# A change to a kernel

A Trainium2 kernel in raw Bass. Each change is traced through the code before it is run; then its result is given, and at the end why.

## The inputs

From the reference program:

~~~python
kernel_name = 'mk_gnn_resnorm_d1_gnn_r16_bf87d7'
_drawn_inputs = setup_inputs
def setup_inputs(seed: int=0):
    np.random.seed(seed)
    _w = jnp.asarray
    def _rec_inputs():
        import jax
        import jax.numpy as jnp
        _gk = jax.random.key(seed)
        x = 0.0002542 + 0.9999 * jax.random.normal(jax.random.fold_in(_gk, 1), (6250, 128), jnp.float32)
        src = jax.random.randint(jax.random.fold_in(_gk, 2), (100000,), 0, 6250, jnp.int32)
        dst = jnp.minimum((6250 * jax.random.uniform(jax.random.fold_in(_gk, 3), (100000,)) ** 2.0).astype(jnp.int32), 99999)
        _o = jnp.argsort(dst, stable=True)
        src = src[_o]
        dst = dst[_o]
        edge_type_4 = jax.random.randint(jax.random.fold_in(_gk, 12), (100000,), 0, 4, jnp.int32)
        return (x, src, dst, edge_type_4)
    x, src, dst, edge_type_4 = _rec_inputs()
    def _L0_gnn_setup():
        import jax, jax.numpy as jnp
        import numpy as np
        N_NODES = 6250
        N_EDGES = 40000
        D = 128
        N_REL = 4
        N_LAYERS = 3
        def _rgcn_conv(x, edge_index, edge_type, W, root, bias):
            src, dst = (edge_index[0], edge_index[1])
            x_src = x[src]
            out = x @ root + bias
            for r in range(N_REL):
                mask = (edge_type == r).astype(x.dtype)
                s = jax.ops.segment_sum(x_src * mask[:, None], dst, num_segments=N_NODES)
                c = jax.ops.segment_sum(mask, dst, num_segments=N_NODES)
                mean = s / jnp.maximum(c, 1.0)[:, None]
                out = out + mean @ W[r]
            return out
        key = jax.random.key(seed)
        k = jax.random.split(key, 6)
        edge_index = jax.random.randint(k[0], (2, N_EDGES), 0, N_NODES, dtype=jnp.int32)
        edge_type = jax.random.randint(k[1], (N_EDGES,), 0, N_REL, dtype=jnp.int32)
        x_init = jax.random.normal(k[2], (N_NODES, D), dtype=jnp.float32)
        scale = 1.0 / np.sqrt(D)
        weights = jax.random.normal(k[3], (N_LAYERS, N_REL, D, D), dtype=jnp.float32) * scale
        roots = jax.random.normal(k[4], (N_LAYERS, D, D), dtype=jnp.float32) * scale
        biases = jax.random.normal(k[5], (N_LAYERS, D), dtype=jnp.float32) * 0.01
        return {'edge_index': edge_index, 'edge_type': edge_type, 'x_init': x_init, 'weights': weights, 'roots': roots, 'biases': biases}
    _L0_gnn_all = _L0_gnn_setup()
    _L0_gnn_in = {k: v for k, v in _L0_gnn_all.items() if k in ('weights', 'roots', 'biases')}
    del _L0_gnn_all
    return {'x': x, 'src': src, 'dst': dst, 'edge_type_4': edge_type_4, 'L0_gnn_weights': _L0_gnn_in['weights'], 'L0_gnn_roots': _L0_gnn_in['roots'], 'L0_gnn_biases': _L0_gnn_in['biases']}
def setup_inputs(seed=0):
    import zlib
    import numpy as np
    out = dict(_drawn_inputs(seed))
    spreads = {}
    factors = {'L0_gnn_biases': 7.639}
    for name, (base, spread) in spreads.items():
        noise = np.random.default_rng([zlib.crc32(name.encode()), seed]).standard_normal(out[name].shape)
        drawn = base * np.exp(spread * noise) if base else spread * noise
        out[name] = jnp.asarray(drawn.astype(out[name].dtype))
    for name, factor in factors.items():
        out[name] = (out[name] * factor).astype(out[name].dtype)
    return out
~~~

## The kernel

This version passes the check below. Parts that the changes do not touch are left out, as marked.

~~~python
import itertools
import math
import numpy as np
import concourse.bass as bass
import concourse.mybir as mybir
from contextlib import ExitStack
F32 = mybir.dt.float32
I32 = mybir.dt.int32
U8 = mybir.dt.uint8
BF16 = mybir.dt.bfloat16
F16 = mybir.dt.float16
F32R = mybir.dt.float32r
# ... lines 13 to 15 left out
P = 128
D = 128
NR = 4
# ... lines 19 to 34 left out
class Plan:
    def __init__(self, N, E):
# ... lines 37 to 45 left out
        while len(self.win) < max(WINDOWS):
            h, w = g, len(self.win)
            while h + 1 < NG // 2 and node(h + 1) - node(g) <= SPAN and (w < DENSE or h < g + FOUR):
# ... lines 49 to 63 left out
        self.D = min(DENSE, len(self.win))
# ... lines 65 to 67 left out
        self.at, m = [], 0
        for (_, _, c), k in zip(self.win, self.parts):
            self.slot0.append(n)
            self.at.append(m)
# ... lines 72 to 87 left out
        assert P not in self.reaches
# ... lines 89 to 132 left out
def schedule(pl, R, first, spare):
# ... lines 134 to 137 left out
    def cost(li, it):
# ... lines 139 to 144 left out
            c, m = pl.win[it[1]][2], len(pl.pieces[it[2]])
            if it[1] in pl.built[li]:
                return m * (0.44 + 0.22 * c), 0.44 * m * c, 1.0 * m
            return m * 0.44, 0.0, 0.4 * m
        if it[0] == "T":
            return 0.3, 0.0, 0.0
        if it[0] in "BD":
            m, half = len(pl.duos[it[2]]), pl.shared[li]
            return (0.23 if it[0] == "B" else 0.46) * m, (0.45 if half else 0.36) * m, (0.3 if half else 0.44) * m
        return {"N": (0.0, 2.0, 0.0), "M": (0.0, 0.0, 0.0), "F": (0.0, 0.7, 0.0), "G": (0.9, 0.6, 0.0)}[it[0]]
    for li in range(NL):
        W, KH, sparse = pl.W[li], pl.KH[li], pl.sparse[li]
        NS = len(sparse)
        ntile = [min(4, pl.NT - 4 * g) for g in sparse]
        gather = GATHER[li > 0]
        start = START_PE if li == 0 else 0.0
        pe = dve = act = start
        pool = START_POOL if li == 0 else 0.0
        arrive, eaten, items = [], [], []
        dense = []
        bins = lambda w: [("P", w, g) for g in range(pl.win[w][0], pl.win[w][1])]
        xs = [("X", li, b) for b in range(NX)]
        if 0 in pl.binned[li]:
            for n, it in enumerate(bins(0)):
                dense.append(it)
                if n % 2 and xs:
                    dense.append(xs.pop(0))
            dense += xs + [("N", 0)]
        for w in range(pl.D, W):
            assert li
        for w in range(min(W, pl.D)):
            nxt = bins(w + 1) if w + 1 in pl.binned[li] else []
            many = len(nxt)
            for k in range(NPC):
                if li and w == 0 and k % 2 == 0:
                    dense.append(("X", li, k // 2))
                dense.append(("C", w, k))
                if k == 6 and w:
                    dense.append(("G", w - 1))
                while nxt and (many - len(nxt)) * (NPC - 6) < many * (k + 1):
                    dense.append(nxt.pop(0))
                if k == NPC - 4:
                    dense.append(("M", w))
                    if w + 1 in pl.binned[li]:
                        dense.append(("N", w + 1))
                if k == NPC - 2 and w + 1 == pl.D and w + 1 < W:
# ... lines 191 to 196 stand in the diff
            for k in range(ND):
                if k % 2 == 0 and k // 2 + 1 < len(pl.quads):
                    dense.append(("T", w, k // 2 + 1))
# ... lines 200 to 216 stand in the diff
        done, late = KH, list(range(KH))
        after = [min([c for c in range(1, W) if pl.need[pl.win[c][0]] > k], default=W) for k in late]
        ready, row_at = [], 0.0
        batch, batches, added = [], [], [0, 0]
        log = [(-1e9, 0)]
        if li == 0:
            items.append(("A", tuple(("Z", w) for w in pl.straight)))
        def summed(it):
            nonlocal batch
            if not batch and len(batches) > 1:
                flush()
            items.append(it)
            batch.append((it, pe))
            if len(batch) >= (BANK if NS - len(eaten) > LAST else 2):
                batches.append(batch)
                batch = []
        def flush():
            b = batches.pop(0)
            items.append(("A", tuple(it for it, _ in b)))
            for it, _ in b:
                added[it[0] == "G"] += 1
            log.append((pe, added[0]))
        def settled():
            m = 0
            while m < len(late) and (added[1] >= after[late[m]] if after[late[m]] < W else added[1] == W and full >= KH):
                m += 1
            return m
        def step_pool():
            nonlocal pool
            n = len(arrive)
            if n >= NS:
                return False
            before = n - R
            if li == 0:
                before = -1 if n < first else n - R
            if before >= len(eaten):
                return False
            pool = max(pool, eaten[before] if before >= 0 else 0.0) + ntile[n] * gather
            arrive.append(pool + land)
            return True
        while True:
            while pool <= pe + 2 and step_pool():
                pass
            while batches and batches[0][-1][1] + (LAG if NS - len(eaten) > LAST else LAG / 4) < pe:
                flush()
            if len(eaten) == NS and not dense:
# ... lines 263 to 265 left out
                while batches:
# ... lines 267 to 269 left out
            closing = n >= NS - 2 and not dense
            if closing and n == NS - 2 and (batch or batches):
# ... lines 272 to 274 left out
                while batches:
# ... lines 276 to 279 left out
            nx = dense[0] if dense else None
            x_done = not any(it[0] == "X" for it in dense)
            over = n == NS and not dense
            more = li < NL - 1 and x_done and (done < full or settled())
            if closing and n == NS - 2 and li < NL - 1 and (ready or more):
                if more and len(ready) < 3:
                    k = done if done < full else late.pop(0)
# ... lines 287 to 289 left out
                else:
                    items.append(("E", ready.pop(0)[0]))
# ... lines 292 to 296 left out
            elif over and li < NL - 1 and not ready and more:
                ks = [late.pop(0) if done + j >= full else done + j for j in range(min(2, full - done + len(late)))]
# ... lines 299 to 305 left out
            elif ready and (pe >= max(ready[0][1] + EASE, row_at + ROWS) or (over and (len(ready) > 2 or not more))):
                items.append(("E", ready.pop(0)[0]))
# ... lines 308 to 310 left out
            elif more and len(ready) < 3:
                k = done if done < full else late.pop(0)
# ... lines 313 to 324 left out
            elif nx and (free or nx[0] != "G") and (nx[0] != "C" or li or n >= min(spare, NS)) and (n == NS or (nx[0] == "X" and not li) or due <= pe):
                dense.pop(0)
# ... lines 327 to 330 left out
                if nx[0] == "F" and nx[1] + 1 < min(W, pl.D) and not pl.second[li][nx[1]] and not pl.second[li][nx[1] + 1]:
# ... lines 332 to 336 left out
            elif n < NS or dense:
# ... lines 338 to 353 left out
def rgcn_kernel(nc, x, src, dst, typ, weights, roots, biases, c_ident, c_iota, c_tri, c_col, c_need,
# ... lines 355 to 357 left out
    NP, NG, NT, NB, NSL, TH = pl.NP, pl.NG, pl.NT, pl.NB, pl.NSL, pl.TH
    NT4 = NP * 8
    NW = NB * P + P
    NK = NR * N
    R = 9
    NS = 6
# ... lines 364 to 369 left out
    TB = 3
# ... lines 371 to 388 left out
    DN, NKB, NQD, ND = pl.D, pl.NK, len(pl.quads), len(pl.duos)
# ... lines 390 to 406 left out
    t_of, lasts = {}, []
# ... lines 408 to 410 left out
    for li, items in enumerate(layers):
        for n, it in enumerate(items):
# ... lines 413 to 420 left out
            elif it[0] == "C" and it[1] in pl.built[li]:
                for i in pl.pieces[it[2]]:
                    t_of[li, it, i] = len(t_uses)
                    ta += 1
                    t_uses.append(("s_tA", ta))
            elif it[0] == "T":
                t_of[li, it] = len(t_uses)
# ... lines 428 to 431 left out
            elif it[0] == "B":
                t_of[li, it] = len(t_uses)
                duo_no[li, it[1], it[2]] = len(duo_no)
                t_uses.append(("s_gv", len(duo_no)))
            elif it[0] in "EY":
                t_of[li, ("E", it[1])] = len(t_uses)
                ny += 1
                t_uses.append(("s_yev", NB + ny))
            elif it[0] == "L":
                t_of[li, it] = len(t_uses)
# ... lines 442 to 448 left out
        last = [n for n, g in enumerate(pl.sparse[li]) if pl.need[g] <= k]
        return acc_of[li, ("S", last[-1])] if last else acc_of[li, ("Z", pl.straight[-1])]
    y_no = {(0, k): k for k in range(NB)}
    for li, items in enumerate(layers):
        for it in items:
# ... lines 454 to 456 left out
    for li, items in enumerate(layers):
        for it in items:
# ... lines 459 to 465 left out
    f_no = {(li, ("F", w)): wbase[li] + w for li in range(NL) for w in range(pl.W[li])}
    pairs, first_of, of_block, last_of = [], {}, {}, {}
    for li, it in ((li, it) for li, items in enumerate(layers) for it in items):
# ... lines 469 to 482 left out
    with ctx:
        sb = lambda name, shape, dt=F32: ctx.enter_context(nc.sbuf_tensor(name, shape, dt))
# ... lines 485 to 498 left out
        for n, (li, g) in enumerate(sgroups):
# ... lines 500 to 507 left out
        run3 = lambda z: z.rearrange("p (a c) -> p a c", a=3)
        odd_f, odd_h = sb("odd_f", [P, sum(c + 4 for c in pl.reaches)]), sb("odd_h", [P, sum(NR * c + 4 for c in pl.strides)], F16)
        key_at = [sum(NR * c + 4 for c in pl.strides[:j]) for j in range(len(pl.strides))]
        keys_of = {c: rows3(odd_h[:, o:o + NR * c + 4], NR * c) for o, c in zip(key_at, pl.strides)}
# ... lines 512 to 556 left out
        recr, reck = sb("recr", [P, NSL], F16), sb("reck", [P, NSL])
# ... lines 558 to 570 left out
        blk16 = V[:, 4 * WB + 4 * TH + 4 * (NP + 2):4 * WB + 4 * TH + 4 * (NP + 2) + TH // 2].bitcast(F16)
        ms = V[:, 0:NR * P]
        vfree = 4 * WB + 4 * TH + 4 * (NP + 2) + TH // 2
        in_v = (NR * P + OH + NPB * PBW // 2 - vfree) // P
        in_s = 4 * len(XS)
        in_w = in_s + in_v
        ohk = V[:, NR * P:NR * P + NO * (KD + 2) // 2].bitcast(F16).rearrange("p (v c) -> p v c", v=NO)[:, :, 0:KD + 1]
        ohs = V[:, NR * P + OH - NQ * 2 * P:NR * P + OH].bitcast(F16).rearrange("p (b c i) -> p b c i", b=NQ, i=4)
        by4 = lambda z: z.rearrange("p (c i) -> p c i", i=4)
        pb = V[:, NR * P + OH:NR * P + OH + NPB * PBW // 2].bitcast(F16).rearrange("p (v c) -> p v c", v=NPB)
        pbp = lambda v: by4(pb[:, v, 0:4 * P])
        pbn = lambda v: by4(pb[:, v, 4 * P:8 * P])
        pbc = lambda v, n: by4(pb[:, v, 8 * P:8 * P + 8 * n])
        pbe = lambda v, n: by4(pb[:, v, 8 * P + 8 * max(width):8 * P + 8 * max(width) + 4 * n])
        st = sb("st", [P, 4, 6])
        mv = sb("mv", [P, 4, 2])
        sd = sb("sd", [P, 4])
        rs = sb("rs", [P, 4])
        relmax = st[0:NP, 0, 0:2]
        epst = sb("epst", [P, 1])
        zx = yst[:, :, 0:NR * D].rearrange("p s (j f) -> p s j f", f=D)
        scn = pl.SCN
        RX = RW + 2
        early = 10 * RX + (scn + 1) // 2
        room = early + P + 2 * (NP + 2)
        KX = [NR * pl.stride[w] for w in pl.straight]
        tail_at, OX = room + NB * P, max(KX) + 2
        with nc.sbuf_tensor("rows", [P, tail_at + NOX * OX], F32) as U:
            pass
        okx = [U[:, tail_at + b * OX:tail_at + (b + 1) * OX] for b in range(NOX)]
        xe = [flat(s, s + 1)[:, 0:k] for s, k in zip(XS, KX)]
        xn = U[:, room:room + NB * P].rearrange("p (k f) -> p k f", f=D)
        onesf = U[:, early:early + P]
        carry = U[0:2, early + P:early + P + 2 * (NP + 2)].rearrange("r (a c) -> r a c", a=2)
        row = lambda i, dt=F32: U[0:NP, i * RX:i * RX + RW].bitcast(dt)
        a_src, a_typ, a_idx, a_dstf, a_rel = row(0, I32), row(1, I32), row(3), row(4), row(5)
        a_dstx = U[0:NP, 2 * RX:3 * RX].bitcast(I32)
        a_dst = a_dstx[:, 1:RW + 1]
        odd, upper2, own, vB, vA = row(0, I32), row(1, I32), row(7), row(8), row(9)
        T0, T1, T2 = row(3), row(4), row(5)
        mine, high, low, a_w = row(5, I32), row(8, I32), row(9, I32), row(6)
        sc = U[:, 10 * RX:10 * RX + (scn + 1) // 2].bitcast(F16)
        m16 = U[:, 6 * RX:6 * RX + (scn + 1) // 2].bitcast(F16)
        mask0 = ring[:, 0:(scn + 1) // 2].bitcast(F16)
        brep = U[:, 3 * RX:3 * RX + (scn + 1) // 2].bitcast(F16)
        rep_of = lambda i: brep[:, 0:pl.span[i] * pl.parts[pl.phases[i][0]]].rearrange("p (b t) -> p b t", t=pl.span[i])
# ... lines 617 to 625 stand in the diff
        aring = sb("aring", [P, AS, CH, KD], F16)
        def counts(w, s):
            if small_counts[w]:
                return aring[:, s].rearrange("p i c -> p (i c)").bitcast(U8)[:, 0:CH * KD].rearrange("p (i c) -> p i c", c=KD)
            return aring[:, s]
        rest = tail_at + NOX * OX - (2 * NB * P + over + AS * CH * KD // 2)
        if rest > 0:
            sb("rest", [P, rest])
        psGR, psRB = ps("psGR", [P, 512]), ps("psRB", [P, 512])
        psG, psR = psGR[:, 0:P], psRB[:, 0:P]
        part = [psGR, psRB]
        psY = [ps("psY0", [P, 512]), ps("psY1", [P, 512])]
        psT = [ps("psT0", [P, 512]), ps("psT1", [P, 512])]
        psD, psB = ps("psD", [P, 512]), ps("psB", [P, 512])
        psC = [psD, psB]
        assert RW == 1024
        same = [psRB[0:NP, :], psB[0:NP, :]]
        xbank = [psT[v % 2] for v in range(len(pl.straight))]
        headed = -(-((scn + 1) // 2) // P)
        in_t = in_w + (NL - 1) * (NR + 1)
        ring_of = {j: headed + j - in_t for j in range(in_t, min(in_t + 4 * R - headed, NXT))}
        ring_of.update({j: j - in_t - (4 * R - headed) for j in range(in_t + 4 * R - headed, NXT)})
        def x_row(j):
            if j < in_s:
                return flat(XS[j // 4], XS[j // 4] + 1)[:, j % 4 * P:(j % 4 + 1) * P]
            if j < in_w:
                return V[:, vfree + (j - in_s) * P:vfree + (j - in_s + 1) * P]
            if j < in_t:
                l, r = divmod(j - in_w, NR + 1)
                return wt[:, 1 + l, r, :] if r < NR else rt[:, 1 + l, :]
            return ring[:, ring_of[j] * P:(ring_of[j] + 1) * P]
        tbank = lambda u: (psT + psY)[u % TB]
        banks_of = lambda li, w: psC[pl.second[li][w]]
        names = ("s_e0 s_e1 s_e2 s_k0 s_k1 s_c s_x0 s_x1 s_x2 s_b s_w0 s_w1 s_fill s_idx s_dst s_tot s_prod s_end s_car s_aw s_vio "
                 "s_tp s_tev s_fl s_small s_sm s_st s_xt s_pb s_pc s_pv s_pu "
                 "s_ym s_rm s_yev s_rev s_tA s_tV s_S s_pe s_acc s_fin s_sq s_sd s_no s_v2 s_v3 "
                 "s_mask s_copy s_rep s_bd s_oh s_dn s_fd s_fp s_wd s_mb s_xa s_cv tSP tPE tACT tDVE tPOOL gd gp s_xw s_n1 "
                 "s_bt s_ot s_oa s_oz s_bg s_gv s_ok s_bdn s_xi s_xk s_xz s_xo s_xpe s_xe s_xg").split()
        q = {n: sem(n) for n in names}
        s_ring = [sem(f"s_ring{i}") for i in range(R)]
        s_spare = [sem(f"s_spare{i}") for i in range(SPARE)]
        s_xr = [sem(f"s_xr{i}") for i in range(NXT // 4)]
        s_yd = [sem(f"s_yd{i}") for i in range(YS)]
        s_hd = [sem(f"s_hd{i}") for i in range(YS)]
        s_as = [sem(f"s_as{i}") for i in range(AS)]
# ... lines 671 to 788 left out
        def sp_fast(e):
# ... lines 790 to 815 left out
            for li, items in enumerate(layers):
# ... lines 817 to 856 left out
                for it in items:
# ... lines 858 to 882 left out
                    elif it[0] == "M":
                        w = it[1]
                        f = f_no[li, ("F", w)]
# ... lines 886 to 889 left out
                    elif it[0] == "C":
# ... lines 891 to 896 left out
                        while li and order and last_piece[chunk_no[li, 0, 0] + loaded - AS] <= piece_no[li, it] + TAHEAD:
                            load_chunk(li, *order.pop(0))
# ... lines 899 to 929 left out
        def rows_at(n, i, m):
            s = spare_of(n)
            if s is None:
                at = place_of(n) * 512 + i * P
                return ring[0:m, at:at + P]
# ... lines 935 to 971 left out
        def y_bank(li, k):
            if li == 0:
                return psY[k % 2]
            return tbank(t_of[li - 1, ("E", k)])
        def pe_block(e, li, k):
# ... lines 977 to 982 left out
            if li:
                t_free(e, t_of[li - 1, ("E", k)])
# ... lines 985 to 1017 left out
        def pe_rank(e, i):
            w0, w1 = pl.phases[i][0], pl.phases[i][-1] + 1
            n = (w1 - w0) * pl.parts[w0]
            t = tot[:, pl.at[w0]:pl.at[w0] + n]
# ... lines 1022 to 1131 left out
        def pe_fast(e):
# ... lines 1133 to 1136 left out
            for li, items in enumerate(layers):
                for pos, it in enumerate(items):
# ... lines 1139 to 1169 left out
                    elif it[0] == "G":
                        f = f_no[li, ("F", it[1])]
# ... lines 1172 to 1177 left out
                    elif it[0] == "L":
                        e.wait_ge(q["s_acc"], acc_at[li, pos])
                        u = t_of[li, it]
                        t_free(e, u)
                        for j, k in enumerate(it[1]):
                            last = e.transpose(tbank(u)[0:bw[k], j * D:(j + 1) * D],
                                               B[:, P * k:P * k + bw[k]], ident[:])
                        last.then_inc(q["s_fin"], 1)
        def pe_bins(e, w, g):
            a, b, _ = pl.win[w]
            n, v = width[w], g % NPB
            if g == a and w:
# ... lines 1190 to 1192 left out
                if taken:
                    e.wait_ge(q["s_fd"], f_no[li, ("F", taken[-1])] + 1)
# ... lines 1195 to 1204 left out
        def pe_chunk(e, li, it):
# ... lines 1206 to 1210 left out
            f = f_no[li, ("F", w)]
# ... lines 1212 to 1216 left out
            bank = banks_of(li, w)
            def dense(slot, i, t_at, ends):
# ... lines 1219 to 1226 left out
            if not built:
                e.wait_ge(q["s_cv"], cc + 1)
                for i in ks:
                    dense(slot, i, None, i == ks[-1])
                return
            for i in ks:
                u = t_of[li, it, i]
                t_free(e, u)
                for j in range(c):
                    v = of_block[w, i] + j
                    e.wait_ge(q["s_oh"], v + 1)
                    e.matmul(tbank(u)[:, 0:KD], ohs[:, batch_of[v][0] % NQ, :, batch_of[v][1]], ohk[:, v % NO, 0:KD], start=(j == 0),
                             stop=(j == c - 1)).then_inc(q["s_bd"], 1)
                behind.append((slot, i, u, i == ks[-1]))
                if len(behind) > 2:
                    dense(*behind.pop(0))
            while kc == NPC - 1 and behind:
                dense(*behind.pop(0))
        def bank_free(e, li, w):
            last = [v for v in range(w) if pl.second[li][v] == pl.second[li][w]]
            e.wait_ge(q["s_fd"], f_no[li, ("F", last[-1])] + 1 if last else wbase[li])
        def pe_spread(e, li, it):
            _, w, k = it
            u = t_of[li, it]
            e.wait_ge(q["s_n1"], w + 1)
            t_free(e, u)
            for j, b in enumerate(pl.quads[k]):
                o = pl.slot0[w] + b
                last = e.matmul(tbank(u)[:, j * P:(j + 1) * P], recr[:, o:o + 1].to_broadcast([P, P]), ident16[:],
                                start=True, stop=True)
            last.then_inc(q["s_bt"], 1)
        def pe_pick(e, li, it):
            _, w, k = it
            u, n = t_of[li, it], quad_no[li, w, k // 2]
            t_free(e, u)
            s, count = made[li, w, k // 2]
            e.wait_ge(q[s], count)
            for j, b in enumerate(pl.duos[k]):
                o = (b % 4) * P
                blocks = [i for i in (2 * b, 2 * b + 1) if i < NB]
                for i in blocks:
                    m = bw[i]
                    last = e.matmul(tbank(u)[:, j * 2 * D:(j + 1) * 2 * D], oT[0:m, n % 2, i % 2, o:o + P], xs[0:m, :, i, :],
                                    start=(i == blocks[0]), stop=(i == blocks[-1]))
            last.then_inc(q["s_bg"], 1)
        def pe_sums(e, li, it):
            _, w, k = it
            n, c = duo_no[li, w, k], NR * pl.stride[w]
            if k == 0:
                bank_free(e, li, w)
            e.wait_ge(q["s_gv"], n + 1)
            e.wait_ge(q["s_ok"], n + 1)
# ... lines 1279 to 1285 stand in the diff
            n = y_no[li, k]
            e.wait_ge(q["s_ym"], n + 1)
            if n >= YS:
                e.wait_ge(s_yd[n % YS], stored(n - YS))
            if n - YS >= NB:
                e.wait_ge(s_hd[n % YS], rows_stored(n - YS))
            if li and n % NB == 0:
                e.wait_ge(q["s_xw"], NX * li)
            e.activation(yst[0:bw[k], n % YS, 0:NR * D], y_bank(li, k)[0:bw[k], :], ACT.Copy).then_inc(q["s_yev"], 1)
        def act_rows(e, li, k):
            n = y_no[li, k]
            e.wait_ge(q["s_rm"], n + 1)
            e.activation(yst[0:bw[k], n % YS, NR * D:(NR + 1) * D], psY[1][0:bw[k], P:P + D], ACT.Copy)
            e.activation(B[:, P * k:P * k + bw[k]], psY[1][:, 0:bw[k]], ACT.Identity,
                         bias=bt[:, li:li + 1]).then_inc(q["s_rev"], 1)
        layouts = [(pl.span[i], pl.parts[p[0]]) for i, p in enumerate(pl.phases)]
        fresh = [i for i in range(2, len(layouts)) if layouts[i] != layouts[i - 1]]
        def slot_free(e, n):
            if n > 1:
                last = [v for (l, w, k), v in duo_no.items() if quad_no[l, w, k // 2] == n - 2][-1]
                e.wait_ge(q["s_bg"], last + 1)
        def scalar_engine(e):
            e.dma_start(ident[:], c_ident).then_inc(q["s_c"], 16)
            e.dma_start(xn[:, 0:nxt0, :], x[0:nxt0 * P, :].rearrange("(k p) f -> p k f", p=P)).then_inc(q["s_x0"], 16)
            e.dma_start(wt[:, 0], weights[0].rearrange("r i o -> i r o")).then_inc(q["s_w0"], 16)
            e.dma_start(rt[:, 0], roots[0]).then_inc(q["s_w0"], 16)
            e.dma_start(bt[:], biases.rearrange("l o -> o l")).then_inc(q["s_b"], 16)
            e.dma_start(xn[:, nxt0:nxt1, :], x[nxt0 * P:nxt1 * P, :].rearrange("(k p) f -> p k f", p=P)).then_inc(q["s_x1"], 16)
            e.wait_ge(q["s_c"], 16)
            e.activation(sd[:, 0:1], ident[:, 0:1], ACT.Copy)
            def cp(b):
                e.wait_ge(q["s_st"], b + 1)
                n = min(4 * P, N - 4 * P * b)
                e.activation(B[:, 4 * P * b:4 * P * b + n], psT[b % 2][:, 0:n], ACT.Copy).then_inc(q["s_tA"], 1)
            cp(0)
            for k in range(NB):
                if k % 4 == 0 and k // 4 + 1 < NX:
                    cp(k // 4 + 1)
                act_out(e, 0, k)
            e.wait_ge(q["s_b"], 16)
            for b in range(NX):
                n = min(4 * P, N - 4 * P * b)
                e.wait_ge(q["s_rm"], min(4 * b + 4, NB))
                e.activation(B[:, 4 * P * b:4 * P * b + n], psY[b % 2][:, 0:n], ACT.Identity,
                             bias=bt[:, 0:1]).then_inc(q["s_rev"], min(4, NB - 4 * b))
            def repeated(i):
# ... lines 1332 to 1334 left out
                e.activation(rep_of(i), iota[:, 0:m].unsqueeze(2).to_broadcast([P, m, pl.span[i]]), ACT.Copy).then_inc(q["s_rep"], 1)
            def copied(i):
# ... lines 1337 to 1339 left out
                e.activation(sc[:, 0:n], m16[:, 0:n], ACT.Copy).then_inc(q["s_copy"], 1)
            def x_apart(j):
# ... lines 1342 to 1344 left out
                e.activation(run3(okx[j % NOX][:, 0:k + 1]), keys_of[k // NR], ACT.Abs, bias=nkey[:, j:j + 1]).then_inc(q["s_xz"], 1)
# ... lines 1346 to 1353 left out
            def x_out(v):
                e.wait_ge(q["s_xpe"], xends[v])
                e.activation(xe[v], xbank[v][:, 0:KX[v]], ACT.Copy).then_inc(q["s_xe"], 1)
# ... lines 1357 to 1375 left out
        def act_fast(e):
            def values(g):
# ... lines 1378 to 1382 left out
                for i in range(4):
                    t = 4 * g + i
                    last = e.activation(pbc(v, n)[:, n:2 * n, i], pbe(v, n)[:, :, i], ACT.Copy, scale=val1[:, t:t + 1])
                last.then_inc(q["s_pv"], 1)
            def apart(li, it):
# ... lines 1388 to 1390 left out
                for b in range(2):
                    last = e.activation(oT[:, n % 2, b, 0:m * P], tbank(t_of[li, it])[:, 0:m * P], ACT.Abs, bias=dumpc[:, 4 + b:5 + b])
                last.then_inc(q["s_oz"], 1)
                e.wait_ge(q["s_oz"], made[li, it[1], it[2]][1])
                e.activation(oT[:, n % 2, 0:2, 0:m * P], oT[:, n % 2, 0:2, 0:m * P], ACT.Relu, bias=dumpc[:, 6:7], scale=-1.0
                             ).then_inc(q["s_oa"], 1)
            values(0)
            lb, spread = 0, None
            for li, items in enumerate(layers):
                order = [it for it in items if it[0] == "C"]
                turned = set()
                def turn(it):
                    if it in turned or it[1] in pl.built[li]:
                        return
                    turned.add(it)
                    n, cc, m = piece_no[li, it], chunk_no[li, it[1], it[2] // 2], len(pl.pieces[it[2]])
                    o = it[2] % 2 * PIECE
                    if n == cbase[li] and dbase[li]:
                        e.wait_ge(q["s_bdn"], dbase[li])
                    e.wait_ge(s_as[cc % AS], 16 * (cc // AS + 1))
                    e.wait_ge(q["s_dn"], n - AF + 1)
                    e.activation(afull[:, n % AF, 0:m, :], counts(it[1], cc % AS)[:, o:o + m, :], ACT.Copy).then_inc(q["s_cv"], 1)
                def handle(it):
                    nonlocal lb
                    if it[0] == "E":
                        act_out(e, li + 1, it[1])
                        act_rows(e, li + 1, it[1])
                    else:
                        m = len(it[1])
                        e.wait_ge(q["s_sq"], lb + 1)
                        e.activation(sd[:, 0:m], mv[:, 0:m, 1], ACT.Sqrt, bias=epst[:, 0:1]).then_inc(q["s_sd"], 1)
                        lb += 1
                held, widened = None, 0
                for pos, it in enumerate(items):
                    if held and (it[0] in "ELXFPBY" or widened >= LATER or (it[0] == "C" and it[1] in pl.built[li])):
                        handle(held)
                        held = None
                    if it[0] in "EL":
                        held, widened = it, 0
                    elif it[0] == "Y":
                        act_out(e, li + 1, it[1])
                    elif it[0] == "H":
                        act_rows(e, li + 1, it[1])
                    elif it[0] == "P":
                        if it[2] + 1 < pl.G1[-1]:
                            values(it[2] + 1)
                    elif it[0] == "X":
                        for o, s_in in x_parts(e, it):
                            last = e.activation(o(0), s_in, ACT.Copy)
                        last.then_inc(q["s_xa"], 1)
# ... lines 1441 to 1449 stand in the diff
                            spread = None
                    elif it[0] == "T":
                        spread = li, it
                    elif it[0] == "F" and it[1] + 1 == DN and it[1] + 1 < pl.W[li]:
                        if not by_dve(*spread):
                            e.wait_ge(q["s_dn"], piece_no[li, ("C", it[1], NPC - 1)] + 1)
                            apart(*spread)
                        spread = None
                    elif it[0] == "C" and it[1] not in pl.built[li]:
                        n = it[1] * NPC + it[2]
                        for ahead in order[n:n + TAHEAD + 1]:
                            turn(ahead)
                        widened += 1
                    elif it[0] == "C" and it[1] in pl.built[li]:
                        _, w, kc = it
                        n, cc = piece_no[li, it], chunk_no[li, w, kc // 2]
                        c, m, half = pl.win[w][2], len(pl.pieces[kc]), kc % 2 * PIECE
                        if n == 0:
                            e.wait_ge(q["s_vio"], 1)
                            e.wait_ge(q["s_pe"], SPARE)
                        if n >= AF:
                            e.wait_ge(q["s_dn"], n - AF + 1)
                        for j, i in enumerate(pl.pieces[kc]):
                            u = t_of[li, it, i]
                            e.wait_ge(q["s_bd"], of_block[w, i] + c)
                            e.activation(afull[:, n % AF, j, :], tbank(u)[:, 0:KD], ACT.Copy).then_inc(q["s_tA"], 1)
                        if cc >= AS:
                            e.wait_ge(s_as[cc % AS], 16 * (cc // AS))
                        e.wait_ge(q["s_tA"], t_uses[u][1])
                        e.activation(counts(w, cc % AS)[:, half:half + m, :], afull[:, n % AF, 0:m, :], ACT.Copy).then_inc(q["s_cv"], 1)
                if held:
                    handle(held)
        def x_parts(e, it):
            n = x_no[it]
            _, l, b = it
            ks = list(range(4 * b, min(4 * b + 4, NB)))
            if l:
                e.wait_ge(q["s_dn"], cbase[l])
                if dbase[l]:
                    e.wait_ge(q["s_bg"], dbase[l])
            else:
                e.wait_ge(q["s_vio"], 1)
            e.wait_ge(s_xs[n % YS], 16 * sum(len(z_moves(list(range(4 * c, min(4 * c + 4, NB)))))
                                             for _, _, c in x_order[n % YS:n + 1:YS]))
            return [(lambda s, a=a, c=c, rr=rr: xs[0:rr, s, ks[a]:ks[a] + c - a, :].rearrange("p k f -> p (k f)"),
                     yst[0:rr, n % YS, a * P:c * P]) for a, c, rr in z_parts(ks)]
        def vector_engine(e):
# ... lines 1497 to 1519 left out
            for w, (_, _, c) in enumerate(pl.win):
                e.memset(most_w[:, w:w + 1], float(pl.stride[w] - 1))
                last = e.memset(cap[:, pl.at[w]:pl.at[w] + pl.parts[w]], float(min(c * P, 255) if w and c <= 2 else c * P))
# ... lines 1523 to 1549 left out
            def rank_counts(i):
# ... lines 1551 to 1555 left out
                if i == 0:
                    link(e.tensor_tensor(m3, blk[:, c0:c1].unsqueeze(1).to_broadcast([P, NB, n]),
                                         iota[:, 0:NB].unsqueeze(2).to_broadcast([P, NB, n]), ALU.is_equal))
                else:
                    e.wait_ge(q["s_rep"], 1 + sum(j <= i for j in fresh))
                    m = max([1] + [j for j in fresh if j <= i])
                    link(e.tensor_tensor(m3, blk16[:, c0:c1].unsqueeze(1).to_broadcast([P, nb, n]), rep_of(m)[:, 0:nb, 0:n],
                                         ALU.is_equal))
# ... lines 1564 to 1567 left out
                t3 = tot[:, pl.at[ws[0]]:pl.at[ws[0]] + nw * nb].rearrange("p (b w) -> p b w", w=nw)
# ... lines 1569 to 1573 left out
            def rank_scan(i):
# ... lines 1575 to 1578 left out
                k0, k = pl.at[ws[0]], nw * nb
# ... lines 1580 to 1615 left out
            def records():
# ... lines 1617 to 1619 left out
                for r in range(NR):
                    e.tensor_scalar(tmask[:, :, r], tmpi, float(r), None, ALU.is_equal)
# ... lines 1622 to 1645 left out
            for h in range(2):
                e.tensor_tensor(same[h], a_dstx[:, h * H:h * H + H], a_dstx[:, h * H + 1:h * H + H + 1], ALU.is_equal)
            link(e.tensor_tensor(chk[:, 7:8], a_dstx[:, RW:RW + 1], a_dstx[:, RW + 1:RW + 2], ALU.is_equal))
# ... lines 1649 to 1743 left out
            link(e.tensor_tensor(rowt[0:1, 0, 0, 0:NP - 3], brow[0:1, 0, 0:NP - 3], brow[0:1, 0, 3:NP], ALU.is_equal))
# ... lines 1745 to 1749 left out
        def dve_fast(e):
# ... lines 1751 to 1755 left out
            def build(n):
# ... lines 1757 to 1763 left out
                for i, t in enumerate(tiles[g]):
                    last = e.tensor_scalar(run3(picks(n, i)), odd_of[pl.reach[g]], relc[:, t:t + 1], wc[:, t:t + 1],
                                           ALU.is_equal, ALU.mult)
                last.then_inc(q["s_S"], 1)
            def add(li, sums):
                for i, it in enumerate(sums):
# ... lines 1770 to 1773 left out
                    if i == 0:
# ... lines 1775 to 1779 left out
                        if in_g:
                            e.wait_ge(q["s_fp"], f_no[li, ("F", max(in_g))] + 1)
# ... lines 1782 to 1788 left out
            def bins(g):
# ... lines 1790 to 1794 left out
                e.tensor_tensor(pbe(v, n), by4(irep[:, 0:4 * n]), of4(colc, n), ALU.is_equal).then_inc(q["s_pc"], 1)
                e.tensor_tensor(pbp(v), by4(irep[:, 0:4 * P]), of4(place[:, 0, :], P), ALU.is_equal)
                e.tensor_tensor(pbn(v), by4(irep[:, 0:4 * P]), of4(place[:, 1, :], P), ALU.is_equal)
# ... lines 1798 to 1800 left out
            def onehots(upto):
                while built[0] < min(upto, len(pairs)):
                    v = built[0]
                    w, i, j = pairs[v]
                    at = pl.slot0[w] + i * pl.win[w][2] + j
# ... lines 1806 to 1811 left out
                    if not first:
                        m = len(batches[n])
                        e.tensor_tensor(ohs[:, n % NQ, :, 0:m], by4(irep[:, 0:4 * P])[:, :, 0:m],
                                        recr[:, at:at + m].unsqueeze(1).to_broadcast([P, P, m]), ALU.is_equal)
                    e.tensor_scalar(run3(ohk[:, v % NO, :]), keys_of[KD // NR], reck[:, at:at + 1], None, ALU.is_equal
# ... lines 1817 to 1826 left out
            def last_stage(b, it):
                ks = it[1]
                z = zx[:, b % NZ]
                u = t_of[NL - 1, it]
                e.wait_ge(q["s_fin"], b + 1)
                e.wait_ge(s_z[b % NZ], z_uses[b][0])
                for a, c, rr in z_parts(ks):
                    last = e.tensor_tensor(z[0:rr, a:c, :], tbank(u)[0:rr, a * D:c * D].rearrange("p (k f) -> p k f", f=D),
                                           z[0:rr, a:c, :], ALU.add)
                last.then_inc(q["s_tV"], 1)
                e.wait_ge(q["s_tV"], t_uses[u][1])
                if b:
                    e.wait_ge(q["s_sd"], b)
                for j, k in enumerate(ks):
                    last = e.bn_stats(st[0:bw[k], j, :], z[0:bw[k], j, :])
                link(last)
                for j, k in enumerate(ks):
                    last = e.bn_aggr(mv[0:bw[k], j, :], st[0:bw[k], j, :])
                last.then_inc(q["s_sq"], 1)
            def last_stage2(b, it):
                ks = it[1]
                z = zx[:, b % NZ]
                e.wait_ge(q["s_sd"], b + 1)
                link(e.reciprocal(rs[:, 0:len(ks)], sd[:, 0:len(ks)]))
                for j, k in enumerate(ks):
                    rr = bw[k]
                    last = e.tensor_scalar(z[0:rr, j, :], z[0:rr, j, :], mv[0:rr, j, 0:1], rs[0:rr, j:j + 1],
                                           ALU.subtract, ALU.mult)
                last.then_inc(q["s_no"], 1)
            def take(w):
                n, o = width[w], pl.slot0[w] * 1
                e.wait_ge(q["s_pu"], pl.win[w][1])
                e.tensor_scalar(recr[:, o:o + n], psB[:, 0:n], -1.0, None, ALU.add)
                e.tensor_scalar(reck[:, o:o + n], psB[:, n:2 * n], -1.0, None, ALU.add)
                g = starts[w + 1]
                link(e.tensor_scalar(cnt[:], iota[0:NR, :], delta[0:NR, w:w + 1], cf4[:, g % 2, g // 2:g // 2 + 1],
                                     ALU.is_equal, ALU.mult))
                g = starts[w]
                link(e.tensor_tensor(cnt[:, 0:1], cnt[:, 0:1], cf4[:, g % 2, g // 2:g // 2 + 1], ALU.max))
                link(e.scalar_tensor_tensor(cnt[:], psB[0:NR, 3 * P:4 * P], 1.0, cnt[:], ALU.max, ALU.max))
                link(e.reciprocal(weights_of(w), cnt[:]))
                e.sem_inc(q["s_n1"], 1)
            def compare(li, it):
                n, m = quad_no[li, it[1], it[2]], len(pl.quads[it[2]])
                e.wait_ge(q["s_bt"], n + 1)
                slot_free(e, n)
                for b in range(2):
                    last = e.tensor_scalar(oT[:, n % 2, b, 0:m * P], tbank(t_of[li, it])[:, 0:m * P], dumpc[:, 2 + b:3 + b], None,
                                           ALU.is_equal)
                last.then_inc(q["s_ot"], 1)
# ... lines 1877 to 1888 stand in the diff
            y_stored(e, 0)
            e.wait_ge(q["s_xpe"], in_w)
            bins(0)
            lb, pending, spread = 0, None, None
            for li, items in enumerate(layers):
                for pos, it in enumerate(items):
                    if pending and it[0] != "C":
                        last_stage2(*pending)
                        pending = None
                    if it[0] == "S":
                        n = sbase[li] + it[1]
                        if n + SHEAD < sbase[1]:
                            build(n + SHEAD)
                        ahead(li, pos)
                    elif it[0] == "A":
                        add(li, it[1])
                    elif it[0] == "P":
                        if it[2] + 1 < pl.G1[-1]:
                            bins(it[2] + 1)
                        ahead(li, pos)
                    elif it[0] == "N":
                        take(it[1])
                    elif it[0] == "C" and it[1] in pl.built[li]:
                        onehots(first_of[it, "end"])
                    elif it[0] == "R":
                        k = it[1]
                        e.wait_ge(q["s_acc"], added(li, pos))
                        b = B[:, P * k:P * k + bw[k]]
                        e.tensor_scalar(b, b, 0.0, None, ALU.max).then_inc(q["s_xt"], 1)
                    elif it[0] == "X":
                        parts = x_parts(e, it)
                        e.wait_ge(q["s_xa"], x_no[it] + 1)
                        for o, s_in in parts:
                            last = e.tensor_tensor(o(1), s_in, o(0), ALU.subtract)
                        last.then_inc(q["s_xw"], 1)
                    elif it[0] == "F":
                        w = it[1]
                        f = f_no[li, it]
                        ahead(li, pos)
                        if w < DN:
                            e.wait_ge(q["s_dn"], piece_no[li, ("C", w, NPC - 1)] + 1)
                        else:
                            e.wait_ge(q["s_bdn"], duo_no[li, w, ND - 1] + 1)
                        e.wait_ge(q["s_mb"], 16 * (f + 1))
                        o = ms[:, 0:NR * pl.stride[w]]
                        e.tensor_tensor(o, banks_of(li, w)[:, 0:NR * pl.stride[w]], o, ALU.mult).then_inc(q["s_fd"], 1)
# ... lines 1935 to 1941 left out
                    elif it[0] == "B":
                        _, w, k = it
                        if k + 1 < ND or w + 1 < pl.W[li]:
# ... lines 1945 to 1975 left out
        def equal_keys(limit, dump):
            dve(lambda e, i: e.tensor_scalar(g_kb, iota[:], 0.0, g_key, ALU.mult, ALU.add))
            step("PE", lambda e, i: e.transpose(psT[1][:, 0:P], g_kb, ident[:]))
            dve(lambda e, i: e.tensor_scalar(g_m, psT[1][:, 0:P], g_key, None, ALU.is_equal))
            dve(lambda e, i: e.tensor_tensor(g_ml, g_m, lower, ALU.mult))
            dve(lambda e, i: e.tensor_reduce(g_pri, g_ml, AX.X, ALU.add))
            dve(lambda e, i: e.tensor_scalar(g_f, g_pri, 0.0, None, ALU.is_equal))
# ... lines 1983 to 2059 left out
        def general(e, name):
            token = {n: q["t" + n] for n in ("SP", "PE", "ACT", "DVE", "POOL")}
            def emit(items, i, follows):
                for n, item in enumerate(items):
# ... lines 2064 to 2076 left out
                    while to is not None and to[0] == "loop":
# ... lines 2078 to 2122 left out
~~~

## The check

Each version is built for the chip and then run in the instruction-level simulator with its race detector on. The run must end, and the outputs must be finite and agree with the reference within bounds. A version can fail by a data race, a semaphore race, a deadlock, NaN or inf, wrong values, a read of memory that it has not written, or a refusal by the build. The simulator fills memory that was never written with NaN and refuses most reads of bytes that still belong to an earlier tile.

## Change 1, to the kernel above

~~~diff
--- before.py
+++ after.py
@@ -191,6 +191,13 @@
                     dense.append(("T", w + 1, 0))
             dense.append(("F", w))
         ND = len(pl.duos)
+        picked = []
+        def sums_of(keep):
+            while len(picked) > keep:
+                w, k = picked.pop(0)
+                dense.append(("D", w, k))
+                if k == ND - 1:
+                    dense.append(("F", w))
         for w in range(pl.D, W):
             nxt = bins(w + 1) if w + 1 in pl.binned[li] else []
             many = len(nxt)
@@ -200,17 +207,17 @@
                 elif k == ND - 1 and w + 1 < W:
                     dense.append(("T", w + 1, 0))
                 dense.append(("B", w, k))
-                if k:
-                    dense.append(("D", w, k - 1))
+                picked.append((w, k))
+                sums_of(2)
                 if k == 3:
                     dense.append(("G", w - 1))
-                while nxt and (many - len(nxt)) * (ND - 4) < many * (k + 1):
+                while nxt and k > 1 and (many - len(nxt)) * (ND - 4) < many * (k + 1):
                     dense.append(nxt.pop(0))
                 if k == ND - 3:
                     dense.append(("M", w))
                     if w + 1 in pl.binned[li]:
                         dense.append(("N", w + 1))
-            dense += [("D", w, ND - 1), ("F", w)]
+        sums_of(0)
         dense.append(("G", W - 1))
         pace = max(1.0, (pool + sum(ntile) * gather - start - ENDING) / sum(max(cost(li, it)) for it in dense))
         due = start
@@ -617,9 +624,9 @@
         xs = sb("xs", [P, 2, NB, D], F32R)
         with nc.sbuf_tensor("afull", [P, AF, PIECE, KD], F32R) as afull:
             pass
-        gs = sb("gs", [P, 2, 2 * 2 * D], F32R)
-        okb = sb("okb", [P, 6, NR * P + 2], F32R)
-        over = 2 * 4 * D + 6 * (NR * P + 2)
+        gs = sb("gs", [P, 3, 2 * 2 * D], F32R)
+        okb = sb("okb", [P, 8, NR * P + 2], F32R)
+        over = 3 * 4 * D + 8 * (NR * P + 2)
         if over < AF * PIECE * KD:
             sb("afull_rest", [P, AF * PIECE * KD - over])
         over = max(over, AF * PIECE * KD)
@@ -1279,7 +1286,7 @@
             for j, b in enumerate(pl.duos[k]):
                 for s in range(2):
                     o = (2 * j + s) * D
-                    last = e.matmul(banks_of(li, w)[:, 0:c], gs[:, n % 2, o:o + D], okb[:, n % 3 * 2 + j, 0:c],
+                    last = e.matmul(banks_of(li, w)[:, 0:c], gs[:, n % 3, o:o + D], okb[:, n % 4 * 2 + j, 0:c],
                                     start=(b == 0 and s == 0), stop=(b == NKB - 1 and s == 1))
             last.then_inc(q["s_bdn"], 1)
         def act_out(e, li, k):
@@ -1441,9 +1448,9 @@
                     elif it[0] == "B":
                         n, m = duo_no[li, it[1], it[2]], len(pl.duos[it[2]])
                         e.wait_ge(q["s_bg"], n + 1)
-                        if n > 1:
-                            e.wait_ge(q["s_bdn"], n - 1)
-                        e.activation(gs[:, n % 2, 0:2 * D * m], tbank(t_of[li, it])[:, 0:2 * D * m], ACT.Copy).then_inc(q["s_gv"], 1)
+                        if n > 2:
+                            e.wait_ge(q["s_bdn"], n - 2)
+                        e.activation(gs[:, n % 3, 0:2 * D * m], tbank(t_of[li, it])[:, 0:2 * D * m], ACT.Copy).then_inc(q["s_gv"], 1)
                         if spread:
                             if not by_dve(*spread):
                                 apart(*spread)
@@ -1877,12 +1884,12 @@
             duos = [(w, k) for _, w, k in duo_no]
             def keys(n):
                 w, k = duos[n]
-                if n > 2:
-                    e.wait_ge(q["s_bdn"], n - 2)
+                if n > 3:
+                    e.wait_ge(q["s_bdn"], n - 3)
                 for j, b in enumerate(pl.duos[k]):
                     at = pl.slot0[w] + b
                     c = pl.stride[w]
-                    last = e.tensor_scalar(run3(okb[:, n % 3 * 2 + j, 0:NR * c + 1]), keys_of[c], reck[:, at:at + 1], None, ALU.is_equal)
+                    last = e.tensor_scalar(run3(okb[:, n % 4 * 2 + j, 0:NR * c + 1]), keys_of[c], reck[:, at:at + 1], None, ALU.is_equal)
                 last.then_inc(q["s_ok"], 1)
             for n in range(SHEAD):
                 build(n)
~~~

### Trace

1. Hunks in order.
 - Schedule head: adds `picked` and `sums_of(keep)`, which emit `D` items, and an `F` after `D(w, ND-1)`.
 - Window loop: `D` now trails `B` by two, also across windows. `k > 1` gates the `P` items. The end-of-window `D`, `F` become one `sums_of(0)` after all windows.
 - Buffers: `gs` goes from 2 to 3 slots, `okb` from 6 to 8 rows, and `over` follows.
 - `pe_sums`: reads `gs` slot `n % 3` and `okb` rows `n % 4 * 2 + j`.
 - ACT `B`: writes `gs[:, n % 3]` and waits `s_bdn >= n - 2` if `n > 2`.
 - DVE `keys`: writes `okb` rows `n % 4 * 2 + j` and waits `s_bdn >= n - 3` if `n > 3`.

2. Item order, run by hand. In the first window w = D the list is B0; B1; B2, D0; B3, D1; and so on to B(ND-1), D(ND-3). Two entries stay in `picked`. The next window gives B(w+1,0), D(w,ND-2); B(w+1,1), D(w,ND-1), F(w); B(w+1,2), D(w+1,0). After the last window `sums_of(0)` emits D(ND-2), D(ND-1), F(W-1), then `("G", W - 1)`. Every duo gets one `D`, in the same order as its `B`, so after D number n `s_bdn` stands at n+1. The closure names `w, k` are locals of `sums_of`, so the outer loop variables are not disturbed. With W == D the list is empty and nothing is emitted.

3. Is `gs` reused too early? Duo 3 writes slot 0, last read by D0. The wait is `s_bdn >= 1`, which is exactly D0 finished. Duo 4 waits for 2, hence D1, the reader of slot 1. In general n waits for n-2 increments, so D number n-3 is done, which is the previous reader of slot n % 3. The increment sits on the last matmul of that `D`, and the Trainium skill states that matmuls finish in program order, so earlier reads are covered too. Duos 0 to 2 have no previous gs user in the counter; `n` continues over layers. The slots match.

4. Is `okb` reused too early? Duo 4 writes rows 0 and 1, read by D0, and waits for `s_bdn >= 1`. Duo n waits n-3 increments, so D number n-4 is done. The greatest row is 3*2+1 = 7, within 8. A duo reads rows j = 0 and 1 only, and `gs` offsets reach (2*1+1)*128+128 = 512, the slot width. The readers wait `s_gv >= n+1` and `s_ok >= n+1`. These indices agree as well.

5. Can the longer lag lock up? PE reaches B n before D n-2. B n needs a bank of `tbank`, with TB = 3. The use three places back can be a B, T, E or L. A B's copy on ACT, say number n-1, needs D n-4, which PE issued after B n-2, ahead of B n. DVE `keys(n+1)`, if called at B n, needs D n-3, issued after B n-1. Even a call one duo further ahead would need only D n-2, which does not depend on that key build. PE's D n-2 needs `s_gv` and `s_ok` for n-2, produced at earlier items. No ring forms. The exact call site of `keys` is left out.

6. Do delayed `E` copies on ACT block PE? `held` is handled at a `B`, `F`, `P`, another `E` and others. A sequence E, T, B uses three banks, and the B item makes ACT handle the E before the bank comes round again. `D` uses no bank of `tbank`, so moving it adds no use.

7. Does the sums bank get cleared while `F` still reads it? D(w+1,0) does `bank_free`, waiting `s_fd` for the last earlier window with the same `pl.second`. F(w) sits in the list after B(w+1,1), and D(w+1,0) after B(w+1,2), so the DVE read the wait needs comes earlier in DVE's list. F(w) itself waits `s_bdn >= duo_no[li, w, ND - 1] + 1`, which PE gives with no need of F(w). With windows in different banks the wait is for an older F. Accumulation of w ends before that of w+1 starts, so two groups never interleave in one bank, and `start=` clears no live group.

8. Do bins collide with the still open window? `pe_bins` writes to the bank that `take` reads, psB, and waits `s_fd` for `taken[-1]`. If `taken[-1]` is w-1, F(w-1) now comes at k = 1 of window w. A `P` at k = 0 would make PE wait on an F whose D(w-1,ND-1) lies behind it in PE's own queue: a deadlock. The added `k > 1` puts the first `P` at k = 2, after F(w-1). The drain still ends by k+1 = ND-4, before `N` at k = ND-3. The lines that form `taken` are partly left out, but the order removes the ring.

9. Do `G` and `M` still follow F? `("G", w - 1)` is at k == 3, after F(w-1) at k == 1. `("M", w)` is at ND-3, after that G for a large ND. `M` loads `ms`, which F(w-1) multiplies in place and G consumes. F(w) waits `s_mb >= 16 * (f + 1)` and now comes still later than M(w). The next M(w+1) comes at ND-3 of the following window, after F(w) and G(w). `f_no` is by window, and F stays in window order.

10. What of `T` and `spread`? T(w+1,0) and T(w,k//2+1) still stand directly before a `B`, and on ACT the branch for `B` consumes `spread`. The F branch there acts only for `it[1] + 1 == DN`, which the diff does not move. `slot_free` counts `s_bg`, whose order is unchanged.

11. Is the overlay with `afull` safe? `gs` and `okb` begin where `afull` began. Layer start: `turn` waits `s_bdn >= dbase[li]` at its first piece, and `sums_of(0)` has emitted all D's of the layer before, so this is reachable. In the other direction, the first gs write waits `s_bg`, posted by PE after the layer's dense matmuls. DVE waits `s_dn` for the last piece of DN-1 at F, though the first `keys` call lies in lines left out.

12. Sizes: gs is 3*512 = 1536 = 3*4*D words; okb is 8*514 = 4112; over is 5648 against 4108 before. If `afull` is larger, `afull_rest` shrinks and nothing moves. Otherwise growth is at most 6160 bytes per partition, partly or wholly taken from `rest`. AF, PIECE, KD and the total are not printed, so no sum can be formed. `aring` is allocated after `over`, so it cannot overlap the larger okb.

13. Weighing: the riskiest new access is a write to a `gs` or `okb` slot while an older `D` reads it, closed by `n - 2` with three slots and `n - 3` with four. The riskiest new order is `P` against F(w-1), closed by `k > 1`. A space refusal remains a small unknown. The forecast is a pass.

Verdict before the run: it passes the check (chance of passing: 84 in 100).

### Result

The version passed the check.

## Why change 1 passed

A near version deadlocked:

~~~text
DeadlockException: Deadlock detected!
simulate(): machine quiescent with 5 timeline(s) still parked — deadlock:
  Core 0: PE waits for DVE, DVE waits for PE.
  The program has branches, so an instruction said to be still to come may never run.
  Core 0: PE is stuck at I-18231 (EventSemaphore, just before kernel.py:1207): s_fd (Sem153) is 29 and must be >= 30. DVE I-34469 (TensorTensor, kernel.py:1941) would add 1, but comes 1 instruction after I-34468, where DVE is stuck; 3 more instructions would add to it.
[cut]
~~~

From that version to this one:

~~~diff
--- before.py
+++ after.py
@@ -212,5 +212,5 @@
                 if k == 3:
                     dense.append(("G", w - 1))
-                while nxt and (many - len(nxt)) * (ND - 4) < many * (k + 1):
+                while nxt and k > 1 and (many - len(nxt)) * (ND - 4) < many * (k + 1):
                     dense.append(nxt.pop(0))
                 if k == ND - 3:
~~~

The change moves `("F", w)` from the end of window w to after `("B", w + 1, 1)`, because `sums_of(2)` keeps two duos back. Bins of the next window, `("P", ...)`, are popped from `nxt` in that same loop. In `pe_bins` the start of a window has `e.wait_ge(q["s_fd"], f_no[li, ("F", taken[-1])] + 1)`, so PE may wait there for an F.

With `k > 1` the first bin follows `("B", w, 2)`. By then `("D", w - 1, ND - 1)` and `("F", w - 1)` are already in the list, so PE has issued the sums that DVE's F needs.

The near version lacks only that condition. There a bin popped at k = 0 comes ahead of F(w - 1) and of its last D as well; at k = 1 `sums_of(2)` has emitted both before the bins are popped. Its message shows PE at an `s_fd` wait, 29 against 30, while the DVE TensorTensor that would add 1 stands one instruction past where DVE is stuck. DVE likely waits there on `s_bdn` for that D, which stands behind PE's own wait; the message does not name DVE's semaphore. The rule comes from the code: here PE runs its `P` and `D` items, and DVE its `F` items, in list order.

On a chip. No chip run of this version is shown, and a pass in the simulator leaves that open.

The trace in hindsight. The forecast was right. Step 8 decided it: it found the ring of PE on `s_fd` and F on a D behind it, and closed it with `k > 1`. The near run confirms that ring. Steps 3 and 4 recount correctly: slot `n % 3` with `n - 2`, rows up to 7 with `n - 3`. The sizes 5648 and 4108 in step 12 also recount. Step 5 rested on the unprinted call of `keys`, step 8 on the partly unprinted `taken`, step 11 on the unprinted first `keys` call, and step 12 on unprinted sizes. The pass settles for the simulator that the larger buffers fit and that no ring forms.

To carry over. When a software pipeline delays an item that releases a bank, check every later-window item that waits for that release: it must stay behind the work of its own engine that the delayed item itself waits for, in the shared list.
